# A change to a kernel

A Trainium2 kernel in raw Bass. Each change is traced through the code before it is run; then its result is given, and at the end why.

## The inputs

From the reference program:

~~~python
kernel_name = 'mk_gnn_resnorm_d4_gnn_r32_e7ddc2'
~~~

The reference program's inputs, by name, type and shape:

~~~text
x: float32 [3125, 96]
src: int32 [50000]
dst: int32 [50000]
edge_attr_32: float32 [50000, 32]
edge_weight: float32 [50000]
L1_gnn_W0: float32 [2, 96, 96]
L1_gnn_b0: float32 [2, 96]
L1_gnn_W1: float32 [2, 96, 96]
L1_gnn_b1: float32 [2, 96]
L1_gnn_W2: float32 [2, 192, 96]
L1_gnn_b2: float32 [2, 96]
L3_gnn_W1_msg: float32 [96, 96]
L3_gnn_W1_edge: float32 [32, 96]
L3_gnn_W1_root: float32 [96, 96]
L3_gnn_b1: float32 [96]
L3_gnn_W2_msg: float32 [96, 96]
L3_gnn_W2_edge: float32 [32, 96]
L3_gnn_W2_root: float32 [96, 96]
L3_gnn_b2: float32 [96]
~~~

## The kernel

This version passes the check below. Parts that the changes do not touch are left out, as marked.

~~~python
from contextlib import ExitStack, contextmanager
import concourse.bass as bass
from concourse import mybir
F32 = mybir.dt.float32
F16 = mybir.dt.float16
BF16 = mybir.dt.bfloat16
I32 = mybir.dt.int32
ALU = mybir.AluOpType
ACT = mybir.ActivationFunctionType
AX = mybir.AxisListType
RMAX = bass.bass_isa.ReduceOp.max
P = 128
N, D, E, DE = 3125, 96, 50000, 32
NB = -(-N // P)
NP = NB * P
TURN = 28
# ... lines 17 to 19 left out
NW = -(-N // (2 * W)) * 2
MORE = -(-T // 8) * 8
CHAINS = 2
STEP = MORE // CHAINS
# ... lines 24 to 28 left out
LANES = 4
# ... lines 30 to 33 left out
GROUP = 4
GROUPS = [(a, min(GROUP, NB - a)) for a in range(0, NB, GROUP)]
NG = len(GROUPS)
ENDS = 5
NEND = NB // ENDS
ROOTS_SAGE = 1 + NEND
# ... lines 40 to 51 left out
BY_ACT = (1, 4, 7, 10, 13, 16, 19, 22)
LIMBS = 4
# ... lines 54 to 57 left out
BY_DVE = tuple(b for b in range(NB) if b not in BY_ACT)
SPLIT_B = 13
EPS = 1e-5
# ... lines 61 to 64 left out
    def sem(name):
        used.append(nc.alloc_semaphore(f"{name}_{tag}"))
        return used[-1]
# ... lines 68 to 75 left out
        self.eng, self.sem, self.n = eng, sem, 0
# ... lines 77 to 80 left out
def carver(at):
    flat, at_byte = at.rearrange("p i n -> p (i n)"), [0]
    def take(name, shape, dtype):
# ... lines 84 to 90 left out
        part = flat[0:shape[0], start:start + count * size // 2]
        part = part if dtype == F16 else part.bitcast(dtype)
# ... lines 93 to 96 left out
def blocks_of(ap):
    return ap.rearrange("p (i f) -> p i f", f=D)
def bc_last(ap, n):
    return ap.unsqueeze(2).to_broadcast([ap.shape[0], ap.shape[1], n])
def square_root(nc, act, m, n, x, blk=slice(0, NB)):
    act.wait_ge(m.var_ready, n)
    nc.scalar.activation(m.sd[:, blk], x[:, blk], ACT.Sqrt).then_inc(m.root_done, 1)
def inverse_root(nc, v, do, m, n, x, blk=slice(0, NB)):
    v.wait_ge(m.root_done, n)
    do(nc.vector.reciprocal(m.sd[:, blk], m.sd[:, blk]))
    do(nc.vector.tensor_tensor(m.nt[:, blk], m.sd[:, blk], m.sd[:, blk], ALU.mult))
    do(nc.vector.tensor_tensor(m.nt[:, blk], m.nt[:, blk], x[:, blk], ALU.mult))
    do(nc.vector.tensor_scalar(m.nt[:, blk], m.nt[:, blk], -0.5, 1.5, ALU.mult, ALU.add))
    do(nc.vector.tensor_tensor(x[:, blk], m.sd[:, blk], m.nt[:, blk], ALU.mult))
def centre(nc, do, m, t, sq, blk):
    do(nc.vector.tensor_reduce(m.st1[:, blk], t[:, blk, :], AX.X, ALU.add))
    do(nc.vector.tensor_scalar(m.st1[:, blk], m.st1[:, blk], 1.0 / D, None, ALU.mult))
# ... lines 114 to 123 stand in the diff
    do(nc.vector.tensor_copy(m.kf[:], k[:, 0:1]))
    do(nc.vector.tensor_scalar(m.kf[:], m.kf[:], 40.0, None, ALU.max))
    do(nc.vector.tensor_scalar(m.kg[:], m.kf[:], -1.0, 254.0 + 13.0, ALU.mult, ALU.add))
    do(nc.vector.tensor_copy(k[:, 0:1], m.kg[:]))
    do(nc.vector.tensor_scalar(scale.bitcast(I32), k[:, 0:1], 23, None, ALU.logical_shift_left))
    do(nc.vector.tensor_scalar(m.kg[:], m.kf[:], 13.0, None, ALU.subtract))
    do(nc.vector.tensor_copy(k[:, 0:1], m.kg[:]))
    do(nc.vector.tensor_scalar(unscale.bitcast(I32), k[:, 0:1], 23, None, ALU.logical_shift_left))
def prepare(nc, m, d):
    with stage(nc, "prepare") as (c, sem):
        sb = carver(m.at[:])
# ... lines 135 to 177 left out
        offr, keys, turned = sem("offsets_read"), sem("slot_keys"), sem("keys_turned")
# ... lines 179 to 207 left out
        def _(v):
# ... lines 209 to 234 left out
            for k in range(TN):
                if k >= 2:
                    v.wait_ge(free, k - 1)
                for out, part, n in ((onehi, hi16, HIGH), (onelo, lo16, LOW)):
                    lanes = part[:, k * TURN:(k + 1) * TURN].rearrange("p (g j) -> p g j", j=LANES)
                    shape = [P, TURN // LANES, n, LANES]
# ... lines 241 to 247 left out
            nc.vector.tensor_scalar(m.dinv[:], m.deg[:], 1.0, None, ALU.add).then_inc(m.var_ready, 1)
            inverse_root(nc, v, do, m, 1, m.dinv[:])
            v.sem_inc(degs, 1)
# ... lines 251 to 339 left out
            v.wait_ge(turned, 1)
# ... lines 341 to 343 left out
        def _(a):
            a.wait_ge(iotas, 3)
            nc.scalar.activation(m.row4[:], bc_last(rowi[:, 0:KEYS], LANES), ACT.Copy).then_inc(spread4, 1)
            square_root(nc, a, m, 1, m.dinv[:])
        @b.tensor
        def _(pe):
# ... lines 350 to 375 left out
            mm.then_inc(turned, 1)
def build_counts(nc, m, d):
    with stage(nc, "build") as (c, sem):
        sb = lambda n, s, t: c.enter_context(nc.sbuf_tensor(n, s, t))
        CH, RING, LEAD, PAIRS = 2 * LANES, 3, 2, 8
        FIXED, CHUNKS = NW // CH, SLOTS // CH
# ... lines 382 to 386 left out
        cleared, largest = sem("spare_columns_cleared"), sem("largest_attribute")
        onehot, product = sem("onehot_chunks"), sem("slot_products")
        copied, added = sem("pairs_copied"), [sem("first_chain_added"), sem("second_chain_added")]
# ... lines 390 to 392 left out
        def _(g):
            nc.gpsimd.memset(m.at[:, :, NW * W:NP], 0.0).then_inc(cleared, 1)
            nc.gpsimd.partition_all_reduce(m.eall_max[:], m.emax[:], P, RMAX).then_inc(largest, 1)
            g.wait_ge(largest, 1)
# ... lines 397 to 404 left out
        def _(a):
            for n in range(SLOTS // 2):
                a.wait_ge(product, 2 * n + 2)
                pair = m.ps[:, n % 8, :].rearrange("p (a k) -> p a k", a=2)[:, :, 0:KEYS]
                if n < NW // 2:
                    nc.scalar.activation(m.at[:, :, 2 * W * n:2 * W * (n + 1)].rearrange("p i (a w) -> p i a w", w=W),
                                         pair.rearrange("p a (i w) -> p i a w", w=W), ACT.Copy).then_inc(copied, 1)
# ... lines 412 to 418 left out
        def _(v):
            nc.vector.memset(blank[:], 0.0).then_inc(emptied, 1)
            def lanes_of(table, q):
                if q < FIXED:
                    return table[:, CH * q:CH * (q + 1)].rearrange("p (h j) -> p h j", h=2)
                at = LANES * (q - FIXED)
                return table[:, NW:SLOTS].rearrange("p (h j) -> p h j", h=CHAINS)[:, :, at:at + LANES]
            def onehots(q):
                if q >= RING:
                    v.wait_ge(product, CH * (q - RING + 1))
                for out, table, n in ((onekey, m.keyT, KEYS), (oneplace, m.lowT, P)):
                    lanes = lanes_of(table, q).unsqueeze(2).to_broadcast([P, 2, n, LANES])
                    iota = m.row4[:, 0:n, :].unsqueeze(1).to_broadcast([P, 2, n, LANES])
                    made = nc.vector.tensor_tensor(out[:, q % RING], lanes, iota, ALU.is_equal)
                made.then_inc(onehot, 1)
# ... lines 434 to 439 left out
            for j in range(STEP):
                if j % LANES == 0 and FIXED + LEAD + j // LANES < CHUNKS:
                    onehots(FIXED + LEAD + j // LANES)
                if j % CH == 0:
                    n = min(CH, STEP - j)
                    for x in range(CHAINS):
                        at = NW + x * STEP + j
# ... lines 447 to 473 left out
def count_product(nc, m, parts, blk, bank, before=None):
# ... lines 475 to 480 left out
def appnp(nc, m, d):
    with stage(nc, "l0") as (c, sem):
        sb = lambda n, s, t: c.enter_context(nc.sbuf_tensor(n, s, t))
        parts = m.parts
# ... lines 485 to 488 left out
        gm, ga = sb("gm", [P, 1], F32), sb("ga", [P, 1], F32)
        back = sb("back", [P, NB], F32)
        un, scl = sb("un0", [P, 1], F32), sb("scl0", [P, 1], F32)
        chain, mx, amx, ready = sem("l0_chain"), sem("g_max"), sem("g_max_all"), sem("g_parts")
        prod, taken, high = sem("l0_products"), sem("l0_product_taken"), sem("high_part")
        tmp1 = sem("l0_partial")
        deep, normed, highs = sb("squares", [P, ENDS, D], F32), sem("x_normed"), sem("x_high_parts")
# ... lines 496 to 548 left out
        def _(v):
# ... lines 550 to 587 left out
            def split_row(k, r):
# ... lines 589 to 591 left out
                nc.vector.tensor_tensor(parts[:, nxt, i, D:2 * D], t2[:, r % 2, :], parts[:, nxt, i, 0:D],
                                        ALU.subtract).then_inc(ready, 1)
            def norm_start(g):
                blk = slice(g * ENDS, (g + 1) * ENDS)
                centre(nc, do, m, g0, deep[:], blk)
                nc.vector.tensor_scalar(m.st2[:, blk], m.st2[:, blk], 1.0 / D, EPS, ALU.mult,
                                        ALU.add).then_inc(m.var_ready, 1)
# ... lines 599 to 603 left out
            def low_part(g):
                blk = slice(g * ENDS, (g + 1) * ENDS)
                v.wait_ge(normed, g + 1)
                v.wait_ge(highs, g + 1)
# ... lines 608 to 632 left out
        def _(pe):
            pe.sem_inc(taken, NBK)
            with pe.Fori(0, STEPS // 2) as k:
                for r in range(2 * NB):
                    pe.wait_ge(taken, 2 * NB * k + (r + 1))
                    before = (lambda s: pe.wait_ge(ready, 2 * NB * k + (r + s + 1))) if r % NB == 0 else None
                    count_product(nc, m, parts[:, r // NB], r % NB, r % NBK, before).then_inc(prod, 1)
def sage(nc, m, d):
    with stage(nc, "l1") as (c, sem):
        sb = lambda n, s, t: c.enter_context(nc.sbuf_tensor(n, s, t))
# ... lines 643 to 648 left out
        bias = m.w[:, 0:4 * D].rearrange("p (l s f) -> p l s f", l=2, s=2)
# ... lines 650 to 652 left out
        xT, aggT = sb("sage_xT", [D, 2, GROUP * P], F32), spare("aggT", [D, 2, P], F32)
        gmx, gm, ga = sb("gmx1", [P, NEND], F32), sb("gm1", [P, 1], F32), sb("ga1", [P, 1], F32)
        un, scl = sb("un1", [P, 1], F32), sb("scl1", [P, 1], F32)
        wl, chain, wready = sem("sage_weights"), sem("sage_chain"), sem("weights_ready")
        wturned, wtc, wprod, spread = sem("w_turned"), sem("wT_copied"), sem("w_products"), sem("b_spread")
        turned, xcp = sem("x_turned"), sem("xT_copied")
# ... lines 659 to 661 left out
        mx, amx, scales = sem("y_max"), sem("y_max_all"), sem("scale_known")
        highs, ready = sem("y_high_parts"), sem("y_parts")
# ... lines 664 to 667 left out
        def _(sp):
            for l in range(2):
                sp.dma_start(w[:, l, 0, :], d.W1[l]).then_inc(wl, 16)
                sp.dma_start(w[:, l, 1, :], d.W0[l]).then_inc(wl, 16)
                sp.dma_start(w[:, l, 2, :], d.W2[l, 0:D, :]).then_inc(wl, 16)
                sp.dma_start(w[:, l, 3, :], d.W2[l, D:2 * D, :]).then_inc(wl, 16)
                sp.dma_start(b01[:, l, 0:1], d.b1[l].rearrange("(f a) -> f a", a=1), allow_slow_non_contiguous=True).then_inc(wl, 16)
                sp.dma_start(b01[:, l, 1:2], d.b0[l].rearrange("(f a) -> f a", a=1), allow_slow_non_contiguous=True).then_inc(wl, 16)
                sp.dma_start(b2[:, l, :], d.b2[l:l + 1, :].to_broadcast([P, D])).then_inc(wl, 16)
            sp.wait_ge(wl, 14 * 16)
        @b.gpsimd
        def _(g):
            g.wait_ge(mx, 1)
            nc.gpsimd.partition_all_reduce(ga[:], gm[:], P, RMAX).then_inc(amx, 1)
        @b.scalar
        def _(a):
            for layer in range(2):
                back = 1.0 / XSCALE if layer == 0 else un[:]
                roots = ROOTS_SAGE + layer * NEND
                for i in range(NB + 4):
                    n = layer * NB + i
                    if i < NB and i % GROUP == 0:
                        h = layer * NG + i // GROUP
                        cols = GROUPS[i // GROUP][1] * P
                        a.wait_ge(turned, h + 1)
                        if h >= 2:
                            a.wait_ge(outd, layer * NB + i - GROUP if i >= 2 * GROUP else NB * layer - (GROUP - i) // GROUP)
                        nc.scalar.activation(xT[:, h % 2, 0:cols], m.ps[0:D, 3, 0:cols], ACT.Copy).then_inc(xcp, 1)
                    if i < NB:
# ... lines 697 to 699 left out
                        nc.scalar.activation(agg[:, n % 2, :], m.ps[:, n % 3, 0:D], ACT.Copy, scale=back).then_inc(half, 1)
                    if n == 0:
                        a.wait_ge(wturned, 1)
                        nc.scalar.activation(wT[:], m.ps[0:D, 6, 0:4 * D],
                                             ACT.Copy).then_inc(wtc, 1)
                    if 1 <= i <= NB:
# ... lines 706 to 708 left out
                        nc.scalar.activation(aggT[:, (n - 1) % 2, :], m.ps[0:D, 4 + (n - 1) % 2, 0:P],
                                             ACT.Copy).then_inc(aggtc, 1)
# ... lines 711 to 716 left out
                if layer == 0:
                    a.wait_ge(scales, 1)
                    for g in range(NEND):
                        nc.scalar.activation(m.parts[:, 0, ends(g), 0:D], y[:, ends(g), :], ACT.Copy,
                                             scale=scl[:]).then_inc(highs, 1)
        @b.vector
        def _(v):
            do = Chain(v, chain)
            def spread_biases():
                v.wait_ge(wl, 14 * 16)
# ... lines 727 to 730 left out
            def fold_weights():
# ... lines 732 to 738 left out
                v.sem_inc(wready, 1)
            def deviation(g):
# ... lines 741 to 746 left out
                nc.vector.scalar_tensor_tensor(m.st2[:, blk], m.st2[:, blk], 1.0 / (D - 1), m.padcol[:, blk], ALU.mult,
                                               ALU.add).then_inc(m.var_ready, 1)
            spread_biases()
            for layer in range(2):
                back = 1.0 / XSCALE if layer == 0 else un[:]
                roots = ROOTS_SAGE + layer * NEND
                for i in range(NB + 4):
# ... lines 754 to 760 left out
                    if 3 <= i <= NB + 2 and last_of(i - 3):
# ... lines 762 to 765 left out
                        if layer == 0:
                            v.sem_inc(normed, 1)
                            do(nc.vector.tensor_reduce(gmx[:, g:g + 1], y[:, blk, :].rearrange("p i f -> p (i f)"), AX.X,
                                                       ALU.max, apply_absolute_value=True))
                        else:
                            do(nc.vector.tensor_tensor(y[:, blk, :], y[:, blk, :], m.x[:, blk, :], ALU.add))
                            centre(nc, do, m, y, deep[:], blk)
                            nc.vector.tensor_scalar(m.st2[:, blk], m.st2[:, blk], 1.0 / D, EPS, ALU.mult,
                                                    ALU.add).then_inc(m.var_ready, 1)
# ... lines 775 to 779 left out
                    if 2 <= i <= NB + 1:
# ... lines 781 to 783 left out
                        nc.vector.scalar_tensor_tensor(term[:, q % 2, :], bias[:, layer, 1, :], m.deg[:, i - 2:i - 1],
                                                       bias[:, layer, 0, :], ALU.mult, ALU.add).then_inc(biased, 1)
# ... lines 786 to 792 left out
                if layer == 0:
                    nc.vector.tensor_reduce(gm[:], gmx[:], AX.X, ALU.max).then_inc(mx, 1)
                    v.wait_ge(amx, 1)
                    scale_of(nc, do, m, ga[:], scl[:], un[:])
                    v.sem_inc(scales, 1)
                    for g in range(NEND):
                        v.wait_ge(highs, g + 1)
                        nc.vector.scalar_tensor_tensor(m.parts[:, 0, ends(g), D:2 * D], y[:, ends(g), :], scl[:],
                                                       m.parts[:, 0, ends(g), 0:D], ALU.mult,
                                                       ALU.subtract).then_inc(ready, 1)
        @b.tensor
        def _(pe):
            for layer in range(2):
                src = m.x if layer == 0 else y
                for i in range(NB + 2):
                    n = layer * NB + i
                    if i < NB:
                        if i % GROUP == 0:
# ... lines 811 to 813 left out
                            if h >= 1:
                                pe.wait_ge(xcp, h)
                            for j in range(count):
                                tr = nc.tensor.transpose(m.ps[0:D, 3, j * P:(j + 1) * P], src[:, i + j, :], m.ident[:])
                            tr.then_inc(turned, 1)
# ... lines 819 to 823 left out
                        count_product(nc, m, m.parts[:, 0], i, n % 3, parts_made).then_inc(prod, 1)
                    if n == 0:
                        pe.wait_ge(wl, 14 * 16)
                        for l in range(2):
                            for s in range(2):
                                at = (2 * l + s) * D
                                tr = nc.tensor.transpose(m.ps[0:D, 6, at:at + D], w[:, l, s, :], m.ident[0:D, 0:D])
                        tr.then_inc(wturned, 1)
                    if n == 1:
                        pe.wait_ge(wtc, 1)
                        pe.wait_ge(spread, 4)
                        for l in range(2):
                            for s in range(2):
                                at = (2 * l + s) * D
# ... lines 838 to 850 left out
                    if i >= 2:
                        q, h = n - 2, layer * NG + (i - 2) // GROUP
                        off = (i - 2) % GROUP * P
                        pe.wait_ge(xcp, h + 1)
# ... lines 855 to 861 left out
def weighted_sum(nc, m, d):
    with stage(nc, "l2") as (c, sem):
        sb = lambda n, s, t: c.enter_context(nc.sbuf_tensor(n, s, t))
# ... lines 865 to 870 left out
        sums = sb("sums", [P, NB, D], F32)
# ... lines 872 to 876 left out
        eld, wl = sem("edges_loaded3"), sem("conv_weights")
        srcti, srctf = sb("srcti", [P, T], I32), sb("srctf", [P, T], F32)
        srct = sb("srct", [P, T], F16)
        stl, stm, sts = sem("sources_turned_loaded"), sem("sources_centred"), sem("sources_stored")
        rep, rowd = sem("carry_column"), sem("carry_row")
        chain, xst = sem("l2_chain"), sem("x_stored")
        fetched = [sem(f"weights_loaded_{r}") for r in range(R)]
# ... lines 884 to 889 stand in the diff
            rows = d.mt.rearrange("(k p a) -> p k a", p=P, a=NP)
            sp.dma_start(d.xt.rearrange("(i p) f -> p i f", p=P), m.x[:]).then_inc(xst, 16)
# ... lines 892 to 904 left out
        def _(g):
            g.wait_ge(xst, 16)
# ... lines 907 to 912 stand in the diff
            do = Chain(v, chain)
            v.wait_ge(eld, 16)
# ... lines 915 to 921 left out
            do(nc.vector.tensor_scalar(mcol[:], mcol[:], 1.0, BIG, ALU.subtract, ALU.mult))
            nc.vector.tensor_scalar(mrep[:], m.ones[:, 0:D], mcol[:], None, ALU.mult).then_inc(rep, 1)
            do(nc.vector.tensor_tensor(e_end[:], m.rowptr[:], m.deg[:], ALU.add))
            do(nc.vector.tensor_scalar(e_end[:], e_end[:], 1.0, 0.0, ALU.subtract, ALU.max))
            do(nc.vector.tensor_copy(m.endi[:], e_end[:]))
            def stream_of(out, x):
# ... lines 928 to 933 left out
                do(nc.vector.tensor_tensor(out[:], out[:], rem[:], ALU.subtract))
# ... lines 935 to 940 left out
            do(nc.vector.tensor_scalar(m.some[:], m.deg[:], 0.0, None, ALU.is_gt))
            v.wait_ge(stl, 16)
            do(nc.vector.tensor_copy(srctf[:], srcti[:]))
            nc.vector.tensor_scalar(srct[:], srctf[:], -float(MID), None, ALU.add).then_inc(stm, 1)
# ... lines 945 to 950 stand in the diff
            for a, n in CUTS[1::2]:
                nc.vector.tensor_copy(wide[:, a:a + n], m.ps[0:D, a // CW, 0:n]).then_inc(wided_v, 1)
            for g in range(NB // ENDS):
                blk = slice(g * ENDS, (g + 1) * ENDS)
                v.wait_ge(back, g + 1)
# ... lines 956 to 962 stand in the diff
            for k in range(2):
                a.dma_start(m.wmr[:, k, 0:D], d.Wmsg[k]).then_inc(wl, 16)
                a.dma_start(m.wmr[:, k, D:2 * D], d.Wroot[k]).then_inc(wl, 16)
                for l in range(LIMBS):
                    a.dma_start(m.we[l * DE:(l + 1) * DE, k, :], d.Wedge[k]).then_inc(wl, 16)
                a.dma_start(m.bias[:, k, :], d.bias[k].rearrange("(a f) -> a f", a=1).to_broadcast([P, D])).then_inc(wl, 16)
            a.wait_ge(whole, 1)
# ... lines 970 to 976 stand in the diff
                pe.wait_ge(fetched[k % R], 16 * (k // R) + 16)
                if k == NB:
# ... lines 979 to 987 left out
            pe.sem_inc(whole, 1)
# ... lines 989 to 997 left out
                tr.then_inc(back, 1)
class TableSems:
# ... lines 1000 to 1005 stand in the diff
            a, n = GROUPS[g]
            if ready:
                ready(a + n - 1)
            if g >= 2:
                pe.wait_ge(q.xcp, base + g - 1)
            for j in range(n):
                tr = nc.tensor.transpose(m.ps[0:D, 5 + g % 2, j * P:(j + 1) * P], x[:, a + j, :], m.ident[:])
            tr.then_inc(q.turned, 1)
        if g >= 1:
            p, (a, n) = g - 1, GROUPS[g - 1]
            pe.wait_ge(q.xcp, base + p + 1)
            if p >= 2:
                pe.wait_ge(q.yc, base + p - 1)
            for j in range(n):
                mm = nc.tensor.matmul(m.ps[:, p % 2, j * D:(j + 1) * D], m.xT[:, (a + j) * P:(a + j + 1) * P], w,
# ... lines 1021 to 1054 stand in the diff
        hotv, hota, gapd = sem("onehots_by_vector"), sem("onehots_by_scalar"), sem("gaps")
        used, closed, picked = sem("onehots_used"), sem("picked_terms_added"), sem("rows_picked")
        paired, seeded = sem("pairs_added"), sem("first_maximum_set")
# ... lines 1058 to 1061 left out
        cgd, res, ost = sem("carries_selected"), sem("result"), sem("out_stored")
# ... lines 1063 to 1065 left out
        by_vector, by_scalar = len(BY_DVE), len(BY_ACT)
        @b.sync
        def _(sp):
# ... lines 1069 to 1071 left out
                sp.dma_start(ea[:, k % 2, :, :], limbs[:, k * TURN:(k + 1) * TURN, :]).then_inc(eal[k % 2], 16)
            def store_run(k, h):
                a, n = STORES[h]
# ... lines 1075 to 1082 stand in the diff
                if k + 2 < TN:
                    sp.wait_ge(terms, NEG * k + NEG)
                    load_ea(k + 2)
                sp.wait_ge(ran, TURN * k + TURN)
                store_run(k, 1)
            for r in rst[0] + rst[1]:
# ... lines 1089 to 1101 stand in the diff
                    for j in range(a, a + n):
                        if j > PICKS or k >= 1:
# ... lines 1104 to 1110 left out
                        nc.gpsimd.indirect_dma_start(msg[:, k % 2, j, :], None, d.yt,
# ... lines 1112 to 1121 left out
        def _(a_):
            sources = d.srct.rearrange("(t e) -> t e", e=P)
            def load_sources(k):
                of = sources[k * TURN:k * TURN + PICKS, :]
                a_.dma_start(srcb[:, k % 2, :, :], of.unsqueeze(0).to_broadcast([P, PICKS, P])).then_inc(srcl[k % 2], 16)
            def onehots(k, blocks):
                for b in blocks:
                    n = BY_ACT.index(b)
                    a_.wait_ge(srcl[k % 2], 16 * (k // 2) + 16)
                    if k >= 1:
                        a_.wait_ge(used, NB * (k - 1) + b + 1)
                    nc.scalar.activation(gap[:], srcb[:, k % 2, :, :].rearrange("p i e -> p (i e)"), ACT.Abs,
                                         bias=m.unshift[:, b:b + 1]).then_inc(gapd, 1)
                    a_.wait_ge(gapd, by_scalar * k + n + 1)
                    nc.scalar.activation(hot[:, b, :], gap[:], ACT.Relu, bias=1.0, scale=-1.0).then_inc(hota, 1)
                    a_.wait_ge(hota, by_scalar * k + n + 1)
            def take_rows(k):
                for i in range(PBANKS):
                    a_.wait_ge(closed, PBANKS * k + i + 1)
                    if k >= 1:
                        a_.wait_ge(paired, PBANKS * (k - 1) + i + 1)
                    nc.scalar.activation(pairs[:, 2 * i:2 * i + 2, :, :].rearrange("p i a f -> p (i a f)"),
                                         m.ps[:, i, 0:4 * D], ACT.Copy).then_inc(picked, 1)
            low = [b for b in BY_ACT if b < SPLIT_B]
            high = [b for b in BY_ACT if b >= SPLIT_B]
            load_sources(0)
            load_sources(1)
# ... lines 1149 to 1156 stand in the diff
            take_rows(0)
            for k in range(TN):
                if k + 1 < TN:
                    onehots(k + 1, high)
                if k + 2 < TN:
                    if k + 3 < TN:
                        a_.wait_ge(hotv, by_vector * (k + 2))
                        load_sources(k + 3)
                    onehots(k + 2, low)
                if k + 1 < TN:
                    take_rows(k + 1)
            if layer == 0:
# ... lines 1169 to 1175 stand in the diff
            def onehots(k, blocks):
                for b in blocks:
                    v.wait_ge(srcl[k % 2], 16 * (k // 2) + 16)
                    if k >= 1:
                        v.wait_ge(used, NB * (k - 1) + b + 1)
                    nc.vector.tensor_scalar(hot[:, b, :], srcb[:, k % 2, :, :].rearrange("p i e -> p (i e)"),
# ... lines 1182 to 1210 stand in the diff
            v.wait_ge(seeded, 1)
            def add_pairs(k, i):
# ... lines 1213 to 1215 left out
            def add_terms(k, e):
# ... lines 1217 to 1219 left out
                nc.vector.tensor_tensor(msg[:, k % 2, a:a + n, :], msg[:, k % 2, a:a + n, :],
                                        blocks_of(m.ps[:, PBANKS + e % EBANKS, 0:n * D]),
                                        ALU.add).then_inc(added, 1)
            for k in range(TN):
                made = [(k + 1, b) for b in high if k + 1 < TN], [(k + 2, b) for b in low if k + 2 < TN]
                made = [x for part in made for x in part]
# ... lines 1226 to 1251 left out
            for g, (a, n) in enumerate(GROUPS):
                v.wait_ge(rd, g + 1)
                nc.vector.tensor_tensor(root[:, a:a + n, :], blocks_of(m.ps[:, 2 + g % 2, 0:n * D]),
                                        bc_mid(m.bias[:, layer, :], n), ALU.add).then_inc(rc, 1)
# ... lines 1256 to 1260 left out
            for g in range(NB // ENDS):
                blk = slice(g * ENDS, (g + 1) * ENDS)
                v.wait_ge(cgd, g + 1)
                do(nc.vector.tensor_tensor(cg[:, blk, :], blocks_of(m.ps[:, g, 0:ENDS * D]),
                                           bc_last(m.nocarry[:, blk], D), ALU.add))
            v.wait_ge(rc, NG)
            copied = 0
            for g in range(NB // ENDS):
                blk = slice(g * ENDS, (g + 1) * ENDS)
                v.wait_ge(rgd[g], 16 * ENDS)
                do(nc.vector.tensor_tensor(rg[:, blk, :], rg[:, blk, :], cg[:, blk, :], ALU.max))
                do(nc.vector.tensor_tensor(rg[:, blk, :], rg[:, blk, :], bc_last(some[:, blk], D), ALU.mult))
                do(nc.vector.tensor_tensor(rg[:, blk, :], rg[:, blk, :], root[:, blk, :], ALU.add))
                do(nc.vector.scalar_tensor_tensor(m.y[:, blk, :], rg[:, blk, :], 0.01, rg[:, blk, :], ALU.mult,
                                                  ALU.max))
# ... lines 1276 to 1298 stand in the diff
                else:
                    pe.wait_ge(hotv, by_vector * k + (BY_DVE.index(b) + 1))
                for i in range(PICKS):
                    if b == 0 and not first and i % 2 == 0:
                        pe.wait_ge(picked, PBANKS * k + (i // 2 + 1 - PBANKS))
                    at = 2 * D * (i % 2)
                    mm = nc.tensor.matmul(m.ps[:, i // 2, at:at + 2 * D], hot[:, b, i * P:(i + 1) * P], parts[:, b, :],
                                          start=(b == 0 and i % 2 == 0), stop=False, skip_group_check=True)
                mm.then_inc(used, 1)
            def close(k, odd, half):
                pe.wait_ge(eal[odd], 16 * half + 16)
                for i in range(PICKS):
                    at = 2 * D * (i % 2)
                    mm = nc.tensor.matmul(m.ps[:, i // 2, at:at + D], ea[:, odd, i, :], wl[:], start=False,
# ... lines 1313 to 1315 left out
            def edge_terms(k, odd, half, first, e):
# ... lines 1317 to 1322 left out
                for j in range(n):
                    mm = nc.tensor.matmul(m.ps[:, PBANKS + e % EBANKS, j * D:(j + 1) * D], ea[:, odd, a + j, :], wl[:],
                                          start=True, stop=True)
                mm.then_inc(terms, 1)
            def turn(k, odd, half, first, more):
                done = 0
                for e in range(NEG):
                    edge_terms(k, odd, half, first, e)
                    if more:
                        upto = -(-(e + 1) * NB // NEG)
                        for b in range(done, upto):
                            pick(k + 1, 1 - odd, half + odd, False, b)
# ... lines 1335 to 1341 stand in the diff
            close(0, 0, 0)
            turn(0, 0, 0, True, True)
# ... lines 1344 to 1351 left out
            for g, (a, n) in enumerate(GROUPS):
                if g >= 2:
                    pe.wait_ge(rc, g - 1)
                for j in range(n):
                    mm = nc.tensor.matmul(m.ps[:, 2 + g % 2, j * D:(j + 1) * D], m.xT[:, (a + j) * P:(a + j + 1) * P],
                                          m.wmr[:, layer, D:2 * D], start=True, stop=True)
# ... lines 1358 to 1361 left out
            if layer == 0:
# ... lines 1363 to 1370 left out
                pe.wait_ge(seld, NG)
            pe.wait_ge(rc, NG)
# ... lines 1373 to 1382 left out
def program(nc, x, src_s, dst_s, w_s, src_rows, dst_rows, eaT, src_t, W0, b0, W1, b1, W2, b2,
# ... lines 1384 to 1389 left out
    d.Wmsg, d.Wedge, d.Wroot, d.bias = [Wm1, Wm2], [We1, We2], [Wr1, Wr2], [c1, c2]
    d.off = dram("off", [SG * P], I32)
    d.mt = dram("weight_matrix", [MB * P * NP], F32)
    d.xt, d.yt = dram("x_table", [NP, D], F32), dram("y_table", [NP, D], F32)
    d.eas = dram("edge_limbs", [LIMBS, DE, T, P], F16)
    d.run, d.srct = dram("run_max", [EP, D], F32), dram("sources_by_tile", [EP], F16)
    with ExitStack() as c:
        sb = lambda n, s, t: c.enter_context(nc.sbuf_tensor(n, s, t))
        m = Names()
        m.ps = c.enter_context(nc.psum_tensor("ps", [P, 8, 512], F32))
        m.x = sb("x_sb", [P, NB, D], F32)
        m.row, m.row16, m.col = sb("row", [P, P], F32), sb("row16", [P, 256], F16), sb("col", [P, 1], F32)
# ... lines 1402 to 1406 left out
        m.var_ready, m.root_done = c.enter_context(nc.semaphore("variances")), c.enter_context(nc.semaphore("roots"))
        m.st1, m.st2 = sb("st1", [P, NB], F32), sb("st2", [P, NB], F32)
        m.ki, m.kf, m.kg = sb("ki", [P, 1], I32), sb("kf", [P, 1], F32), sb("kg", [P, 1], F32)
        m.emax, m.eall_max = sb("emax", [P, 1], F32), sb("emax_all", [P, 1], F32)
        m.es, m.unes = sb("ea_scale", [P, 1], F32), sb("ea_unscale", [P, 1], F32)
        m.before, m.carried = sb("before", [P, PARTS], F32), sb("carried", [P, PARTS], I32)
        with ExitStack() as with_at:
            m.at = with_at.enter_context(nc.sbuf_tensor("at", [P, NB, NP], F16))
# ... lines 1415 to 1423 left out
            m.parts = with_at.enter_context(nc.sbuf_tensor("parts", [P, 2, NB, 2 * D], F16))
# ... lines 1425 to 1433 left out
        m.xT, m.ytab = sb("xT_sb", [D, NP], F32), sb("ytab", [P, NB, D], F32)
        m.wmr, m.we = sb("w_msg_root", [D, 2, 2 * D], F32), sb("w_edge", [LIMBS * DE, 2, D], F32)
        m.bias = sb("conv_bias", [P, 2, D], F32)
# ... lines 1437 to 1443 stand in the diff
def kernel(x, src, dst, edge_attr_32, edge_weight, L1_gnn_W0, L1_gnn_b0, L1_gnn_W1, L1_gnn_b1, L1_gnn_W2,
           L1_gnn_b2, L3_gnn_W1_msg, L3_gnn_W1_edge, L3_gnn_W1_root, L3_gnn_b1, L3_gnn_W2_msg,
# ... lines 1446 to 1449 left out
    def padded(a, rows, value=0):
        a = np.asarray(a)
        out = np.full((rows,) + a.shape[1:], value, a.dtype)
        out[:a.shape[0]] = a
        return out
    s, t = padded(src, EP + P, NP - 1), padded(dst, EP + P, NP - 1)
    ea = padded(edge_attr_32, EP).reshape(P, T, DE)
# ... lines 1457 to 1476 left out
~~~

## The check

Each version is built for the chip and then run in the instruction-level simulator with its race detector on. The run must end, and the outputs must be finite and agree with the reference within bounds. A version can fail by a data race, a semaphore race, a deadlock, NaN or inf, wrong values, a read of memory that it has not written, or a refusal by the build. The simulator fills memory that was never written with NaN and refuses most reads of bytes that still belong to an earlier tile.

## Change 1, to the kernel above

~~~diff
--- before.py
+++ after.py
@@ -114,10 +114,12 @@
     do(nc.vector.tensor_tensor(t[:, blk, :], t[:, blk, :], bc_last(m.st1[:, blk], D), ALU.subtract))
     do(nc.vector.tensor_tensor(sq, t[:, blk, :], t[:, blk, :], ALU.mult))
     do(nc.vector.tensor_reduce(m.st2[:, blk], sq, AX.X, ALU.add))
-def scale_by_deviation(nc, v, do, m, out, t, n):
-    nc.vector.tensor_scalar(m.st2[:], m.st2[:], 1.0 / D, EPS, ALU.mult, ALU.add).then_inc(m.var_ready, 1)
-    inverse_root(nc, v, do, m, n, m.st2[:])
-    do(nc.vector.tensor_tensor(out[:], t[:], bc_last(m.st2[:], D), ALU.mult))
+def variance(nc, m, blk):
+    nc.vector.tensor_scalar(m.st2[:, blk], m.st2[:, blk], 1.0 / D, EPS, ALU.mult, ALU.add).then_inc(m.var_ready, 1)
+def normalise(nc, v, do, m, out, t, g, roots):
+    blk = slice(g * ENDS, (g + 1) * ENDS)
+    inverse_root(nc, v, do, m, roots + g + 1, m.st2[:], blk)
+    do(nc.vector.tensor_tensor(out[:, blk, :], t[:, blk, :], bc_last(m.st2[:, blk], D), ALU.mult))
 def scale_of(nc, do, m, big, scale, unscale):
     k = m.ki
     do(nc.vector.tensor_scalar(k[:, 0:1], big.bitcast(I32), 23, None, ALU.logical_shift_right))
@@ -884,6 +886,8 @@
         used, farg = sem("weights_used"), sem("carried_x_gathered")
         whole, wided, wided_v = sem("sums_done"), sem("sums_copied"), sem("sums_copied_v")
         back = sem("sums_turned_back")
+        bound, bounds = sb("bound", [P, 8], F32), sb("bounds", [P, 8], F32)
+        big, widest, widests = sb("largest", [P, 4], F32), sem("weight_maxima"), sem("weight_maxima_all")
         b = c.enter_context(nc.Block())
         @b.sync
         def _(sp):
@@ -907,6 +911,8 @@
             for q in range(PARTS):
                 nc.gpsimd.indirect_dma_start(far[:, q, :], None, d.xt,
                                              bass.IndirectOffsetOnAxis(m.carried[:, q:q + 1], 0)).then_inc(farg, 16)
+            g.wait_ge(widest, 1)
+            nc.gpsimd.partition_all_reduce(bounds[:], bound[:], P, RMAX).then_inc(widests, 1)
             g.wait_ge(farg, 16 * PARTS)
         @b.vector
         def _(v):
@@ -945,6 +951,27 @@
             do(nc.vector.tensor_scalar(m.shift[:], m.row[:, 0:NB], float(P), m.col[:], ALU.mult, ALU.add))
             do(nc.vector.tensor_scalar(m.shift[:], m.shift[:], -float(MID), None, ALU.add))
             do(nc.vector.tensor_scalar(m.unshift[:], m.shift[:], -1.0, None, ALU.mult))
+            v.wait_ge(wl, 144 + 32 * (LIMBS - 1))
+            do(nc.vector.memset(bound[:], 0.0))
+            for at, part in ((0, m.wmr[:, 0, 0:D]), (1, m.wmr[:, 0, D:2 * D]), (2, m.wmr[:, 1, 0:D]), (3, m.we[:, 0, :]),
+                             (4, m.we[:, 1, :]), (5, m.bias[:, 0, :])):
+                do(nc.vector.tensor_reduce(bound[0:part.shape[0], at:at + 1], part, AX.X, ALU.max,
+                                           apply_absolute_value=True))
+            v.sem_inc(widest, 1)
+            v.wait_ge(widests, 1)
+            col = lambda i: bounds[:, i:i + 1]
+            y0, y1, c1, edge = (big[:, i:i + 1] for i in range(4))
+            do(nc.vector.tensor_scalar(y0, col(0), 1.04 * D, None, ALU.mult))
+            do(nc.vector.tensor_scalar(c1, col(1), 1.04 * D, None, ALU.mult))
+            do(nc.vector.tensor_tensor(c1, c1, y0, ALU.add))
+            do(nc.vector.tensor_tensor(c1, c1, col(5), ALU.add))
+            do(nc.vector.tensor_scalar(edge, col(3), m.eall_max[:], 1.04 * DE, ALU.mult, ALU.mult))
+            do(nc.vector.tensor_tensor(c1, c1, edge, ALU.add))
+            do(nc.vector.tensor_scalar(y1, c1, col(2), 1.04 * D, ALU.mult, ALU.mult))
+            for k, y in enumerate((y0, y1)):
+                do(nc.vector.tensor_scalar(edge, col(3 + k), m.unes[:], None, ALU.mult))
+                do(nc.vector.tensor_tensor(y, y, edge, ALU.max))
+                scale_of(nc, do, m, y, m.scl[:, k:k + 1], m.un[:, k:k + 1])
             v.wait_ge(rowd, 1)
             do(nc.vector.tensor_copy(m.mrow[:], m.ps[0:D, 7, 0:P]))
             v.wait_ge(whole, 1)
@@ -956,7 +983,10 @@
                 do(nc.vector.tensor_tensor(sums[:, blk, :], blocks_of(m.ps[:, (g + 7) % 8, 0:ENDS * D]), m.x[:, blk, :],
                                            ALU.add))
                 centre(nc, do, m, sums, sq[:, blk, :], blk)
-            scale_by_deviation(nc, v, do, m, m.x, sums, ROOTS_SAGE + 3 * NEND + 1)
+                variance(nc, m, blk)
+                if g >= 1:
+                    normalise(nc, v, do, m, m.x, sums, g - 1, ROOTS_SAGE + 3 * NEND)
+            normalise(nc, v, do, m, m.x, sums, NEND - 1, ROOTS_SAGE + 3 * NEND)
         @b.scalar
         def _(a):
             a.dma_start(m.srci[:], d.src_s).then_inc(wl, 16)
@@ -970,7 +1000,8 @@
             for q, n in CUTS[0::2]:
                 nc.scalar.activation(wide[:, q:q + n], m.ps[0:D, q // CW, 0:n], ACT.Copy).then_inc(wided, 1)
             a.wait_ge(wl, 144 + 32 * (LIMBS - 1))
-            square_root(nc, a, m, ROOTS_SAGE + 3 * NEND + 1, m.st2[:])
+            for g in range(NEND):
+                square_root(nc, a, m, ROOTS_SAGE + 3 * NEND + g + 1, m.st2[:], slice(g * ENDS, (g + 1) * ENDS))
         @b.tensor
         def _(pe):
             for k in range(MB):
@@ -1000,6 +1031,7 @@
     def __init__(self, sem):
         self.turned, self.xcp = sem("x_turned"), sem("xT_copied")
         self.yd, self.yc = sem("y_product"), sem("y_copied")
+        self.high, self.low = sem("y_high_parts"), sem("y_low_parts")
 def table_products(nc, pe, m, q, x, w, base, ready=None):
     for g in range(NG + 1):
         if g < NG:
@@ -1021,34 +1053,45 @@
                                       start=True, stop=True)
             mm.then_inc(q.yd, 1)
 def table_turned(nc, a_, m, q, base):
-    for g, (a, n) in enumerate(GROUPS):
-        a_.wait_ge(q.turned, base + g + 1)
-        nc.scalar.activation(m.xT[:, a * P:(a + n) * P], m.ps[0:D, 5 + g % 2, 0:n * P], ACT.Copy).then_inc(q.xcp, 1)
-def table_copy(nc, v, m, q, base, g):
+    for g in range(NG + 1):
+        if g < NG:
+            a, n = GROUPS[g]
+            a_.wait_ge(q.turned, base + g + 1)
+            nc.scalar.activation(m.xT[:, a * P:(a + n) * P], m.ps[0:D, 5 + g % 2, 0:n * P], ACT.Copy).then_inc(q.xcp, 1)
+        if g >= 1:
+            a, n = GROUPS[g - 1]
+            a_.wait_ge(q.yc, base + g)
+            nc.scalar.activation(m.yparts[:, a:a + n, 0:D], m.ytab[:, a:a + n, :], ACT.Copy).then_inc(q.high, 1)
+def table_copy(nc, v, m, q, base, g, scl):
     a, n = GROUPS[g]
     v.wait_ge(q.yd, base + g + 1)
-    nc.vector.tensor_reduce(m.ymax[:, g:g + 1], m.ps[:, g % 2, 0:n * D], AX.X, ALU.max, apply_absolute_value=True)
-    nc.vector.tensor_copy(m.ytab[:, a:a + n, :], blocks_of(m.ps[:, g % 2, 0:n * D])).then_inc(q.yc, 1)
+    nc.vector.tensor_scalar(m.ytab[:, a:a + n, :], blocks_of(m.ps[:, g % 2, 0:n * D]), scl, None,
+                            ALU.mult).then_inc(q.yc, 1)
+    if g >= 1:
+        table_low(nc, v, m, q, base, g - 1)
+    if g == NG - 1:
+        table_low(nc, v, m, q, base, g)
+def table_low(nc, v, m, q, base, g):
+    a, n = GROUPS[g]
+    v.wait_ge(q.high, base + g + 1)
+    nc.vector.tensor_tensor(m.yparts[:, a:a + n, D:2 * D], m.ytab[:, a:a + n, :], m.yparts[:, a:a + n, 0:D],
+                            ALU.subtract).then_inc(q.low, 1)
 def edge_conv(nc, m, d, layer, out):
     with stage(nc, f"conv_{layer}") as (c, sem):
         sb = lambda n, s, t: c.enter_context(nc.sbuf_tensor(n + f"_c{layer}", s, t))
-        root = sb("scaled_y_then_root", [P, NB, D], F32)
-        scaledy = root
+        root = sb("root", [P, NB, D], F32)
+        parts, scl, un = m.yparts, m.scl[:, layer:layer + 1], m.un[:, layer:layer + 1]
         ea = sb("ea", [LIMBS * DE, 2, TURN, P], F16)
         wl, wrest = sb("w_limbs", [LIMBS * DE, D], F16), sb("w_rest", [LIMBS * DE, D], F32)
         msg, pairs = sb("messages", [P, 2, TURN, D], F32), sb("picked_pairs", [P, PICKS, 2, D], F32)
         carT, carr, lastT = sb("carT", [D, P], F32), sb("carr", [P, D], F32), sb("lastT", [D, P], F32)
-        parts = sb("yparts", [P, NB, 2 * D], F16)
         hot = sb("source_onehots", [P, NB, PK], F16)
         after = carver(hot[:])
         rg, cg, qrep = after("rg", [P, NB, D], F32), after("cg", [P, NB, D], F32), after("stream_rep", [P, NB, P], F32)
         srcb, gap = sb("sources_spread", [P, 2, PICKS, P], F16), sb("source_gaps", [P, PK], F16)
-        gm, ga, wm = sb("gmc", [P, 1], F32), sb("gac", [P, 1], F32), sb("wmax", [LIMBS * DE, 1], F32)
-        un, scl = sb("unc", [P, 1], F32), sb("sclc", [P, 1], F32)
         some = sb("some_unscaled", [P, NB], F32)
         q, chain, ydone = TableSems(sem), sem("conv_chain"), sem("ends_done")
-        mx, amx, scales, scaled = sem("y_max"), sem("y_max_all"), sem("scale_known"), sem("y_scaled")
-        highs, split, wscaled = sem("y_high_parts"), sem("y_parts"), sem("edge_weights_scaled")
+        wscaled = sem("edge_weights_scaled")
         yst, eal = sem("y_stored"), [sem("ea_a"), sem("ea_b")]
         got = [[sem(f"rows_{side}_{g}_gathered") for g in range(NEG)] for side in "ab"]
         srcl = [sem("sources_a_loaded"), sem("sources_b_loaded")]
@@ -1075,8 +1118,9 @@
                 sp.dma_start(rdram[:, k * TURN + a:k * TURN + a + n, :], msg[:, k % 2, a:a + n, :]).then_inc(rst[k % 2][h], 16)
             load_ea(0)
             load_ea(1)
-            sp.wait_ge(scaled, 1)
-            sp.dma_start(d.yt.rearrange("(i p) f -> p i f", p=P), scaledy[:]).then_inc(yst, 16)
+            if layer == 0:
+                sp.wait_ge(q.yc, NG)
+            sp.dma_start(d.yt.rearrange("(i p) f -> p i f", p=P), m.ytab[:]).then_inc(yst, 16)
             for k in range(TN):
                 sp.wait_ge(ran, TURN * k + STORES[1][0] + 1)
                 store_run(k, 0)
@@ -1089,13 +1133,13 @@
                 sp.wait_ge(r, 16 * (TN // 2))
             sp.wait_ge(yst, 16)
             if layer == 1:
-                sp.wait_ge(res, 1)
-                sp.dma_start(out.rearrange("(i p) f -> p i f", p=P), m.x[:]).then_inc(ost, 16)
-                sp.wait_ge(ost, 16)
+                for g in range(NEND):
+                    blk = slice(g * ENDS, (g + 1) * ENDS)
+                    sp.wait_ge(res, g + 1)
+                    sp.dma_start(out.rearrange("(i p) f -> p i f", p=P)[:, blk, :], m.x[:, blk, :]).then_inc(ost, 16)
+                sp.wait_ge(ost, 16 * NEND)
         @b.gpsimd
         def _(g):
-            g.wait_ge(mx, 1)
-            nc.gpsimd.partition_all_reduce(ga[:], gm[:], P, RMAX).then_inc(amx, 1)
             g.wait_ge(yst, 16)
             for k in range(TN):
                 for e, (a, n) in enumerate(EGROUPS):
@@ -1149,8 +1193,6 @@
             if layer == 0:
                 table_turned(nc, a_, m, q, 0)
             onehots(0, BY_ACT)
-            a_.wait_ge(scales, 1)
-            nc.scalar.activation(parts[:, :, 0:D], m.ytab[:], ACT.Copy, scale=scl[:]).then_inc(highs, 1)
             a_.wait_ge(hotv, by_vector)
             load_sources(2)
             onehots(1, low)
@@ -1169,7 +1211,8 @@
                 nc.scalar.activation(qrep[:], bc_last(m.last_stream[:], P), ACT.Copy).then_inc(spread, 1)
                 table_turned(nc, a_, m, q, NG)
             if layer == 1:
-                square_root(nc, a_, m, ROOTS_SAGE + 3 * NEND + 2, m.st2[:])
+                for g in range(NEND):
+                    square_root(nc, a_, m, ROOTS_SAGE + 4 * NEND + g + 1, m.st2[:], slice(g * ENDS, (g + 1) * ENDS))
         @b.vector
         def _(v):
             do = Chain(v, chain)
@@ -1182,29 +1225,16 @@
                                             m.shift[:, b:b + 1], None, ALU.is_equal).then_inc(hotv, 1)
             if layer == 0:
                 for g in range(NG):
-                    table_copy(nc, v, m, q, 0, g)
-                v.wait_ge(q.yc, NG)
-            do(nc.vector.tensor_reduce(gm[:], m.ymax[:], AX.X, ALU.max))
-            do(nc.vector.tensor_reduce(wm[:], m.we[:, layer, :], AX.X, ALU.max, apply_absolute_value=True))
-            do(nc.vector.tensor_scalar(wm[:], wm[:], m.unes[:], None, ALU.mult))
-            nc.vector.tensor_tensor(gm[:], gm[:], wm[:], ALU.max).then_inc(mx, 1)
+                    table_copy(nc, v, m, q, 0, g, scl)
             nc.vector.memset(msg[:, 1, TURN - 1, :], -BIG).then_inc(seeded, 1)
-            onehots(0, BY_DVE[:by_vector // 2])
-            v.wait_ge(amx, 1)
-            scale_of(nc, do, m, ga[:], scl[:], un[:])
-            v.sem_inc(scales, 1)
-            nc.vector.tensor_scalar(scaledy[:], m.ytab[:], scl[:], None, ALU.mult).then_inc(scaled, 1)
-            v.wait_ge(scaled, 1)
-            v.wait_ge(highs, 1)
-            nc.vector.tensor_tensor(parts[:, :, D:2 * D], scaledy[:], parts[:, :, 0:D], ALU.subtract).then_inc(split, 1)
-            onehots(0, BY_DVE[by_vector // 2:])
-            do(nc.vector.tensor_scalar(wrest[:], m.we[:, layer, :], scl[:], m.unes[:], ALU.mult, ALU.mult))
+            onehots(0, BY_DVE)
+            do(nc.vector.tensor_scalar(wrest[:], m.we[:, layer, :], scl, m.unes[:], ALU.mult, ALU.mult))
             do(nc.vector.tensor_copy(wl[:], wrest[:]))
             do(nc.vector.tensor_tensor(wrest[:], wrest[:], wl[:], ALU.subtract))
             for l in LOWROWS:
                 do(nc.vector.tensor_copy(wl[l * DE:(l + 1) * DE, :], wrest[l * DE:(l + 1) * DE, :]))
             v.sem_inc(wscaled, 1)
-            do(nc.vector.tensor_scalar(some[:], m.some[:], un[:], None, ALU.mult))
+            do(nc.vector.tensor_scalar(some[:], m.some[:], un, None, ALU.mult))
             low = [b for b in BY_DVE if b < SPLIT_B]
             high = [b for b in BY_DVE if b >= SPLIT_B]
             onehots(1, low)
@@ -1276,23 +1306,27 @@
                 if layer == 0:
                     v.sem_inc(ydone, 1)
                     while sum(GROUPS[copied]) <= g * ENDS:
-                        table_copy(nc, v, m, q, NG, copied)
+                        table_copy(nc, v, m, q, NG, copied, m.scl[:, 1:2])
                         copied += 1
                 if layer == 1:
                     do(nc.vector.tensor_tensor(m.y[:, blk, :], m.y[:, blk, :], m.x[:, blk, :], ALU.add))
                     centre(nc, do, m, m.y, rg[:, blk, :], blk)
+                    variance(nc, m, blk)
+                    if g >= 1:
+                        normalise(nc, v, do, m, m.x, m.y, g - 1, ROOTS_SAGE + 4 * NEND)
+                        v.sem_inc(res, 1)
             if layer == 0:
                 for g in range(copied, NG):
-                    table_copy(nc, v, m, q, NG, g)
-                v.wait_ge(q.yc, 2 * NG)
+                    table_copy(nc, v, m, q, NG, g, m.scl[:, 1:2])
             if layer == 1:
-                scale_by_deviation(nc, v, do, m, m.x, m.y, ROOTS_SAGE + 3 * NEND + 2)
+                normalise(nc, v, do, m, m.x, m.y, NEND - 1, ROOTS_SAGE + 4 * NEND)
                 v.sem_inc(res, 1)
         @b.tensor
         def _(pe):
             if layer == 0:
                 table_products(nc, pe, m, q, m.x, m.wmr[:, 0, 0:D], 0)
                 pe.wait_ge(q.yc, NG)
+                pe.wait_ge(q.low, NG)
             def pick(k, odd, half, first, b):
                 if b in BY_ACT:
                     pe.wait_ge(hota, by_scalar * k + (BY_ACT.index(b) + 1))
@@ -1335,7 +1369,6 @@
                         done = upto
                 if more:
                     close(k + 1, 1 - odd, half + odd)
-            pe.wait_ge(split, 1)
             for b in range(NB):
                 pick(0, 0, 0, True, b)
             pe.wait_ge(wscaled, 1)
@@ -1437,7 +1470,8 @@
         m.last_stream = sb("last_stream", [P, NB], F32)
         m.nocarry, m.some = sb("nocarry", [P, NB], F32), sb("some", [P, NB], F32)
         m.shift, m.unshift = sb("shift", [P, NB], F32), sb("unshift", [P, NB], F32)
-        m.ymax = sb("ymax", [P, NG], F32)
+        m.yparts = sb("yparts", [P, NB, 2 * D], F16)
+        m.scl, m.un = sb("scales", [P, 2], F32), sb("unscales", [P, 2], F32)
         weighted_sum(nc, m, d)
         edge_conv(nc, m, d, 0, out)
         edge_conv(nc, m, d, 1, out)
~~~

### Trace

1. Hunks in order.
- 114: `variance` and `normalise` work per `blk` on `m.st2`, `var_ready`, `root_done`.
- 884: new `bound`, `bounds`, `big`, semaphores `widest`, `widests`.
- 907: GpSimd all-reduce of `bound` into `bounds`.
- 945: VectorE forms bounds from `m.wmr`, `m.we`, `m.bias` and writes `m.scl`, `m.un`.
- 956, 970: l2 roots per group, counts `ROOTS_SAGE + 3 * NEND + g + 1`.
- 1000: `q.high`, `q.low`.
- 1021: `table_turned` writes `m.yparts[..., 0:D]`; `table_copy` scales PSUM banks 0/1 into `m.ytab`; `table_low` writes `D:2 * D`; conv buffers and semaphores removed.
- 1075, 1089: `d.yt` stored from `m.ytab`; output stored per block; GpSimd reduce removed.
- 1149, 1169: ScalarE split removed; conv roots per group.
- 1182, 1276: VectorE scale code and `v.wait_ge(q.yc, ...)` removed; `res` raised per block.
- 1276 (PE), 1335: `pe.wait_ge(q.low, NG)` added, `split` wait removed.
- 1437: `m.yparts`, `m.scl`, `m.un` replace `m.ymax`.

2. Constants: NB = 25, NG = 7 (six groups of 4, one of 1), NEND = 5, ROOTS_SAGE = 6. The old l2 wait for 22 shows `var_ready` and `root_done` at 21 on entry. New l2 counts run 22 to 26. Conv layer 1 starts from 6 + 20 = 26 and runs 27 to 31. Five increments of each semaphore per stage match.

3. Weight wait. The printed DMAs on `wl` are `m.srci` plus 2 × (2 + 4 + 1) = 15, giving 240, and 144 + 32 × 3 = 240. VectorE waits for the full count, so every weight has landed.

4. `bound` is zeroed through `do`, then columns 0 to 5 are reduced: `m.wmr` on 96 partitions, `m.we` and `m.bias` on 128. Columns 6, 7 and rows 96 to 127 of columns 0 to 2 hold the memset zeros, so the all-reduce reads written bytes. The body of `Chain` is left out; `v.sem_inc(widest, 1)` follows a `do` instruction, which is taken as the chain's wait for completion. GpSimd waits `widest`, VectorE waits `widests`. Is there a cycle? GpSimd first waits `xst`, raised by the first SP DMA, and `wl` comes from ScalarE DMAs issued before `a.wait_ge(whole, 1)`. Neither needs VectorE, and `rep` and `stm` are raised earlier. No cycle.

5. `big`: y0, c1, edge, y1 are each written before their first read. Pointer scalars are fp32 `[P, 1]` from partition 0. `m.eall_max` is written in `build_counts`; the writer of `m.unes` is left out.

6. Is the scale safe for F16? `scale_of` gives scale = 2^(140 − k), so the bound maps into [2^13, 2^14). F16 holds up to 65504, so a margin of 4 exists above the bound. A true bound needs |x| ≤ √96 ≈ 9.8 per element with Σ|x| ≤ 96 (Cauchy with unit variance), so |y| ≤ 96·max|W|: y0 is valid. c1 bounds the layer 0 output elementwise, and y1 = c1·max|W|·1.04·96 is valid. The bound is loose by perhaps 2^4 in layer 0 and 2^9 in layer 1. Scaled values then sit near 2^4, the low part near 2^-7, both normal in F16. Precision of about 22 bits survives.

7. Per-block roots in l2. g = 0: `variance` raises 22; ScalarE writes `m.sd[:, 0:5]` and raises `root_done` 22. g = 1: `normalise(g - 1)` waits 22 and touches only columns 0:5 of `sd`, `nt`, `st2`, while ScalarE works on 5:10. The last call waits 26. `variance` has no `do`, but its block is read next by ScalarE behind `var_ready`, and rewritten by VectorE behind `root_done`. `m.x[:, blk]` is overwritten after its own `do` read. Could ScalarE block? Its `wided` copies precede the roots, and `back` depends on those only. Is `m.x` still being read by the `xst` DMA? GpSimd gathers wait `xst`; that order into VectorE runs through left-out PE lines and existed for the old whole write at a point equally behind `back`.

8. Table pipeline, base 0. ScalarE: xcp1; xcp2, wait yc1, high1; xcp3, wait yc2, high2; last g = 7: wait yc7, high7. PE g = 1: turned2, wait xcp1, yd1; g = 2: wait xcp1, turned3, wait xcp2, yd2; g = 3: wait xcp2, turned4, wait xcp3 and yc1, yd3. VectorE: yd1→yc1; yd2→yc2, wait high1; yd3→yc3, wait high2. xcp3 needs yc1, yd2 needs only xcp2, high1 needs yc1. xcp7 needs yc5, yd7 needs xcp7. Every need points backward.

9. `table_low(g)` reads `m.ytab` written on the same engine without `do`. The chain is `yc` g+1 → ScalarE → `high` g+1 → `v.wait_ge(q.high, base + g + 1)`, which closes the read. PE picks read both halves behind `q.low` ≥ 7, which implies `high` 7.

10. Second table, base 7, in layer 0. `sum(GROUPS[copied])` is 4, 8, …; at g = 1 (5) copy 0, g = 2 (10) copy 1, g = 3 (15) copy 2, g = 4 (20) copies 3, 4. Copy 4 (rows 16 to 19) needs yd12, xcp12; PE reaches it after transposing group 5 (row 23), needing `ydone` 5, raised just before. Copy 1 at g = 2: PE transposes group 2 (row 11), `ydone` 3 present; xcp9 precedes ScalarE's wait for yc8; high8 follows yc8. Copy 2 needs xcp10 after yc8, and high9 after yc9. No cycle.

11. New write-after-read: the second table overwrites `m.ytab` while the layer 0 `d.yt` DMA now reads it. GpSimd waits `yst` before gathering, VectorE consumes the gathers in its turn loop, and the copies follow that loop: ordered. `m.yparts` is overwritten by ScalarE after `take_rows`, which waits `closed` behind all picks; VectorE's low part follows `high`. Is `root` still ordered after losing the alias? It only loses the early write through `scaledy` and that write's readers.

12. Removed waits. `v.wait_ge(q.yc, NG)` covered `m.ymax`, now gone. `v.wait_ge(q.yc, 2 * NG)` is replaced in effect by the wait for high14. The final `low` 14 increment has no waiter; layer 1 reads rely on the stage's end, whose lines are left out. In layer 1 the SP store of `m.ytab` and PE picks start without waits on the table and read bytes from the earlier stage under the same names. The removed GpSimd reduce took only `mx`.

13. Output. `res` rises 1 to 5 after each `normalise` `do`; SP stores `m.x[:, blk]`, while VectorE reads later blocks only. `ost` is awaited at the full 80. `hotv` counts are unchanged at 17 per turn.

14. Space. `m.yparts` is 25 × 192 × 2 = 9600 bytes per partition, moved out of the conv stage (neutral there) but new during l2. The l2 total cannot be formed: lines 865 to 870 and 872 to 876 are left out.

15. Weighing. No printed line shows a race, cycle or unwritten read. The riskiest new access is `table_low` reading `m.ytab` and the high half, closed by `v.wait_ge(q.high, base + g + 1)`. Remaining exposure lies in l2 space and the stage end. The forecast is a pass.

Verdict before the run: it passes the check (chance of passing: 77 in 100).

### Result

The version passed the check.

## Why change 1 passed

A near version failed with a data race:

~~~text
PsumBankConflict: PSUM bank conflict (core 0): Activation READ(ps) and the earlier DVE READ(ps) both use PSUM bank 0, partitions 0-31, and nothing orders them: the earlier instruction is DVE instruction #2965 and engine Activation is only synchronized with DVE instructions through #2964.
[cut]
~~~

From that version to this one:

~~~diff
--- before.py
+++ after.py
@@ -1049,10 +1049,9 @@
             if p >= 2:
                 pe.wait_ge(q.yc, base + p - 1)
-                pe.wait_ge(q.high, base + p - 1)
             for j in range(n):
                 mm = nc.tensor.matmul(m.ps[:, p % 2, j * D:(j + 1) * D], m.xT[:, (a + j) * P:(a + j + 1) * P], w,
                                       start=True, stop=True)
             mm.then_inc(q.yd, 1)
-def table_turned(nc, a_, m, q, base, scl):
+def table_turned(nc, a_, m, q, base):
     for g in range(NG + 1):
         if g < NG:
@@ -1062,7 +1061,6 @@
         if g >= 1:
             a, n = GROUPS[g - 1]
-            a_.wait_ge(q.yd, base + g)
-            nc.scalar.activation(m.yparts[:, a:a + n, 0:D], blocks_of(m.ps[:, (g - 1) % 2, 0:n * D]), ACT.Copy,
-                                 scale=scl).then_inc(q.high, 1)
+            a_.wait_ge(q.yc, base + g)
+            nc.scalar.activation(m.yparts[:, a:a + n, 0:D], m.ytab[:, a:a + n, :], ACT.Copy).then_inc(q.high, 1)
 def table_copy(nc, v, m, q, base, g, scl):
     a, n = GROUPS[g]
@@ -1070,5 +1068,10 @@
     nc.vector.tensor_scalar(m.ytab[:, a:a + n, :], blocks_of(m.ps[:, g % 2, 0:n * D]), scl, None,
                             ALU.mult).then_inc(q.yc, 1)
-    v.wait_ge(q.yc, base + g + 1)
+    if g >= 1:
+        table_low(nc, v, m, q, base, g - 1)
+    if g == NG - 1:
+        table_low(nc, v, m, q, base, g)
+def table_low(nc, v, m, q, base, g):
+    a, n = GROUPS[g]
     v.wait_ge(q.high, base + g + 1)
     nc.vector.tensor_tensor(m.yparts[:, a:a + n, D:2 * D], m.ytab[:, a:a + n, :], m.yparts[:, a:a + n, 0:D],
@@ -1189,5 +1192,5 @@
             load_sources(1)
             if layer == 0:
-                table_turned(nc, a_, m, q, 0, scl)
+                table_turned(nc, a_, m, q, 0)
             onehots(0, BY_ACT)
             a_.wait_ge(hotv, by_vector)
@@ -1207,5 +1210,5 @@
             if layer == 0:
                 nc.scalar.activation(qrep[:], bc_last(m.last_stream[:], P), ACT.Copy).then_inc(spread, 1)
-                table_turned(nc, a_, m, q, NG, m.scl[:, 1:2])
+                table_turned(nc, a_, m, q, NG)
             if layer == 1:
                 for g in range(NEND):
~~~

The easiest place to break was the new high half of `m.yparts`, which ScalarE now makes inside `table_turned` while VectorE empties the product banks in `table_copy`.

In the near version both engines waited only for `q.yd`, and both then read `m.ps[:, g % 2, 0:n * D]`. For group 0 that is bank 0, and nothing ordered the two reads. The message names an Activation read and an earlier DVE read of bank 0, partitions 0-31. DVE #2965 is likely the `tensor_scalar` in `table_copy`.

The rule comes from the message, and the Trainium skill, "PSUM — Partial Sum Buffer", agrees with it: two engines on one bank and quadrant collide, even read against read, and the readers get wrong data.

This version has ScalarE read SBUF instead, `m.ytab[:, a:a + n, :]`, behind `a_.wait_ge(q.yc, base + g)`. VectorE is then the only reader of banks 0 and 1 in the table pipeline. For that reason `pe.wait_ge(q.yc, base + p - 1)` alone guards the reuse of a bank, and the PE wait on `q.high` could go. `table_low` reads both `m.ytab` and the high half behind `v.wait_ge(q.high, base + g + 1)`. A run on the chip: not run.

The trace in hindsight. Steps 8 and 9 decided it: the chain from `yc` to `high` to `table_low`. The trace never asked which engines read banks 0 and 1, the risk the near version shows, and step 15 ranked another access first.

Step 6 holds in "|y| ≤ 96·max|W|: y0 is valid", since normalising by variance bounds Σ|x| by 96, but its later "2^4 in layer 0 and 2^9" slack figures were guesses, not derived.

Steps 4 (`Chain`), 5 (`m.unes`), 7 (`back`, `xst`) and 12 (stage end) rested on left-out lines. The pass settles these for the simulator only, and also the l2 space doubt of step 14. Step 7 is also too narrow in "`back` depends on those only": VectorE fills the other cuts of `wide` under `wided_v`, though it does so before it waits for `back`, so no cycle follows.

To carry over. When a change gives a second engine work on a matmul result, list every engine that reads that PSUM bank. A shared wait on the producer's semaphore does not order two engines that read one PSUM bank and quadrant; make one wait for the other or read an SBUF copy.
